# A change to a kernel

A Trainium2 kernel in raw Bass. Each change is traced through the code before it is run; then its result is given, and at the end why.

## The inputs

From the reference program:

~~~python
kernel_name = 'mk_seq_preln_d1_jaxref_r4_9e2440'
~~~

The reference program's inputs, by name, type and shape:

~~~text
L0_attn_x: float32 [2, 1024, 512]
L0_attn_wq: float32 [512, 512]
L0_attn_wk: float32 [512, 128]
L0_attn_wv: float32 [512, 128]
L0_attn_wo: float32 [512, 512]
L0_ffn_gate_W_packed: int32 [4096, 256]
L0_ffn_gate_scales: float32 [4096, 16]
L0_ffn_up_W_packed: int32 [4096, 256]
L0_ffn_up_scales: float32 [4096, 16]
L0_ffn_down_W_packed: int32 [512, 2048]
L0_ffn_down_scales: float32 [512, 128]
~~~

## The kernel

This version passes the check below. Parts that the changes do not touch are left out, as marked.

~~~python
from contextlib import ExitStack
import concourse.bass as bass
import numpy as np
from concourse import mybir
F32 = mybir.dt.float32
F32R = mybir.dt.float32r
BF16 = mybir.dt.bfloat16
FP8 = mybir.dt.float8e5
I32 = mybir.dt.int32
U32 = mybir.dt.uint32
ALU = mybir.AluOpType
ACT = mybir.ActivationFunctionType
AX_X = mybir.AxisListType.X
P = 128
B, T, D = 2, 1024, 512
HEADS, KV_HEADS, HD = 16, 4, 32
REP = HEADS // KV_HEADS
KV = KV_HEADS * HD
MLP, QBLOCK = 4096, 32
TILES = B * T // P
QT_TILES = T // P
DC = D // P
BANK = 512
EPS = 1e-5
MASKED = -1e30
VW = 2 * HD + 1
GELU_C, GELU_A = 0.7978845608028654, 0.044715
GROUP = 2 * P
GROUPS = MLP // GROUP
CHUNKS = B * T // BANK
WORDS = D // 2 * GROUP // P
CODE_SCALE = float(2 ** 14)
class Slots:
    def __init__(self, count, period, first, lag):
        self.count, self.period, self.first, self.lag = count, period, first, lag
    def run(self, eng, emit):
        loops = (self.count - self.first) // self.period
        for j in range(self.first):
            emit(0, j)
        with eng.Fori(0, loops) as k:
            for j in range(self.first, self.first + self.period):
                emit(k, j)
        for j in range(self.first, self.count + self.lag - loops * self.period):
            emit(loops, j)
    def live(self, k, j):
        return not isinstance(k, int) or 0 <= self.period * k + j < self.count
def wait(eng, sem, value):
    if not isinstance(value, int) or value > 0:
        eng.wait_ge(sem, value)
def block_kernel(nc, x_in, wq_in, wk_in, wv_in, wo_in, rope_in, codes_in, scales_in, out):
    with ExitStack() as ctx:
        def sem(name):
            return ctx.enter_context(nc.semaphore(name))
        def in_scope(scope):
            return lambda name, cols, dt=F32: scope.enter_context(nc.sbuf_tensor(name, [P, cols], dt))
        sb = in_scope(ctx)
        x_res = sb("x_res", TILES * D)
        ident = sb("ident", P)
        ident_bf = sb("ident_bf", P, BF16)
        causal = sb("causal", P, BF16)
# ... lines 61 to 65 left out
        minus_half = sb("minus_half", 1)
        xn = [sb(f"xn{r}", D) for r in range(2)]
        lhs_hi = [sb(f"lhs_hi{r}", D, F32R) for r in range(2)]
        lhs_lo = [sb(f"lhs_lo{r}", D, F32R) for r in range(2)]
        neg_part = [sb(f"neg_part{r}", REP * 2) for r in range(2)]
        neg_max = sb("neg_max", REP)
        max_parts = [sb(f"max_parts{r}", REP * 2, F32R) for r in range(2)]
        inv_sum = [sb(f"inv_sum{r}", REP) for r in range(2)]
        with ExitStack() as scope_c:
            sb = in_scope(scope_c)
            q_nat = sb("q_nat", KV_HEADS * TILES * P)
            wo_hi = sb("wo_hi", DC * D, F32R)
            wo_lo = sb("wo_lo", DC * D, F32R)
            attn = [sb(f"attn{r}", D) for r in range(2)]
            with ExitStack() as scope_ab:
                sb = in_scope(scope_ab)
                v_nat = sb("v_nat", KV_HEADS * TILES * HD)
                k_stack = sb("k_stack", KV_HEADS * TILES * P, F32R)
                with ExitStack() as scope_a:
                    sb = in_scope(scope_a)
                    W = D + 2 * KV
# ... lines 87 to 96 left out
                wo_raw = sb("wo_raw", DC * D)
                k_blocks = sb("k_blocks", T, F32R)
                v_blocks = sb("v_blocks", QT_TILES * VW, F32R)
                probs = [sb(f"probs{r}", BANK) for r in range(4)]
                probs_hi = [sb(f"probs_hi{r}", BANK, F32R) for r in range(4)]
                probs_lo = [sb(f"probs_lo{r}", BANK, F32R) for r in range(4)]
                out_t = [sb(f"out_t{r}", BANK) for r in range(2)]
                part_hi = [sb(f"part_hi{r}", P) for r in range(2)]
                part_lo = [sb(f"part_lo{r}", P) for r in range(2)]
                q_parts = [sb(f"q_parts{r}", REP * 4 * HD, F32R) for r in range(2)]
                q_stack = [sb(f"q_stack{r}", REP * P, F32R) for r in range(4)]
            with ExitStack() as scope_d:
                sb = in_scope(scope_d)
                xt_hi = sb("xt_hi", DC * B * T, F32R)
                xt_lo = sb("xt_lo", DC * B * T, F32R)
                wg_hi, wg_lo = [None, None], [None, None]
                wg_hi[0] = sb("wg_hi0", 6 * WORDS, F32R)
                wg_lo[0] = sb("wg_lo0", 6 * WORDS, F32R)
# ... lines 115 to 119 left out
        sb = in_scope(ctx)
# ... lines 121 to 125 left out
        psum = ctx.enter_context(nc.psum_tensor("psum", [P, 8 * BANK], F32))
        def bank(n, cols=BANK, at=0):
            return psum[:, n * BANK + at:n * BANK + at + cols]
        x_in_dma = [sem("x_in_dma0"), sem("x_in_dma1")]
# ... lines 130 to 137 left out
        b_q_hi, b_q_parts, b_qt_ps, b_qt_sb = sem("b_q_hi"), sem("b_q_parts"), sem("b_qt_ps"), sem("b_qt_sb")
        b_by_query, b_part_max, b_max, b_max_hi, b_max_parts, b_mt_ps, b_mt_sb = (sem("b_" + n) for n in (
            "by_query", "part_max", "max", "max_hi", "max_parts", "mt_ps", "mt_sb"))
        b_by_key, b_exp, b_pv = sem("b_by_key"), sem("b_exp"), sem("b_pv")
# ... lines 142 to 157 left out
        def wait_apart(eng, sem, value):
            wait(eng, sem, value)
            if not isinstance(value, int):
                eng.sem_inc(passed[eng.engine])
        def f32(ap):
            return ap.bitcast(F32)
        def by_g(ap, cols):
            return ap.rearrange("p (g c) -> p g c", g=KV_HEADS, c=cols)
        A = Slots(TILES, period=4, first=6, lag=4)
        def x_tile(t):
            return x_res[:, bass.ds(t * D, D)]
        PAIR_CHUNKS = QT_TILES * (QT_TILES + 1) // 2
        UNITS = KV_HEADS * B * QT_TILES
        BS = Slots(KV_HEADS * B * PAIR_CHUNKS, period=PAIR_CHUNKS, first=10, lag=7)
        FIRST_CHUNK = [i * (i + 1) // 2 for i in range(QT_TILES + 1)]
        def chunk(k, j):
            c = j % PAIR_CHUNKS
            i = max(i for i in range(QT_TILES) if FIRST_CHUNK[i] <= c)
            pair = k + j // PAIR_CHUNKS
            return pair, i, c - FIRST_CHUNK[i], QT_TILES * pair + i, PAIR_CHUNKS * k + j
        def unit_ahead(pair, i, ahead):
            pair, i = pair + (i + ahead) // QT_TILES, (i + ahead) % QT_TILES
            u = QT_TILES * pair + i
            return None if isinstance(u, int) and u >= UNITS else (pair, i, u)
        def n_parts(i):
            return -(-(i + 1) * P // BANK)
        PARTS_BEFORE = [REP * sum(n_parts(a) for a in range(i)) for i in range(QT_TILES + 1)]
        def parts(pair, i):
            at = [(h, c) for h in range(REP) for c in range(n_parts(i))]
            return [(PARTS_BEFORE[-1] * pair + PARTS_BEFORE[i] + n, n % 2, h, c, c * BANK,
                     min((i + 1) * P - c * BANK, BANK)) for n, (h, c) in enumerate(at)]
        def parts_ahead(pair, i, kb):
            if not (unit := unit_ahead(pair, i, 2)):
                return None, []
            p = parts(*unit[:2])
            return unit, p[len(p) * kb // (i + 1):len(p) * (kb + 1) // (i + 1)]
        C = Slots(TILES, period=2, first=6, lag=4)
        GROUP_ITEMS = CHUNKS * 2
        DS = Slots(GROUPS * GROUP_ITEMS, period=2 * GROUP_ITEMS, first=GROUP_ITEMS, lag=2)
        PIECE_AT = {2: 0, 4: 1, 6: 2}
        def piece(k, j):
            if j % GROUP_ITEMS in PIECE_AT and DS.live(k, j + GROUP_ITEMS):
                m = PIECE_AT[j % GROUP_ITEMS]
                g = j // GROUP_ITEMS + 1
                return m, g % 2, 6 * k + 3 * g + m
            return None
        def columns(buf, m):
            return buf[:, m * 2 * WORDS:(m + 1) * 2 * WORDS]
        CONSTS_A = 13
        def half_count(k, j):
            return PAIR_CHUNKS // 2 * k + j // 2 + 1
        block = ctx.enter_context(nc.Block())
        @block.sync
        def _(sp):
# ... lines 212 to 218 left out
            sp.dma_start(wo_raw[:].rearrange("p (c n) -> p c n", c=DC),
                         wo_in.rearrange("(c p) n -> p c n", p=P)).then_inc(wo_dma, 16)
            sp.wait_ge(b_out, KV_HEADS * TILES)
            sp.wait_ge(wo_lo_done, 1)
            def load_group(g):
                sp.dma_start(codes[:], codes_in[bass.ds(g, 1), :, :].rearrange("g p w -> (g p) w")
                             ).then_inc(codes_dma, 16)
                sp.dma_start(scales[:], scales_in[bass.ds(g, 1), :, :].rearrange("g s w -> (g s) w").unsqueeze(1)
                             .broadcast_to([P // 16, 16, 3 * WORDS])).then_inc(scales_dma, 16)
# ... lines 228 to 238 left out
        def _(pool):
            passed[pool.engine] = waits_of_pool
            pool.memset(minus_half[:], -0.5).then_inc(consts, 1)
            pool.memset(ident[:], 0.0).then_inc(consts, 1)
            pool.memset(ident_bf[:], 0.0).then_inc(consts, 1)
            pool.memset(causal[:], 0.0).then_inc(consts, 1)
            pool.memset(causal_t[:], 0.0).then_inc(consts, 1)
            for r in range(2):
                first = by_g(k_parts[r][:], P)[:, :, 0:HD]
                pool.memset(f32(first), 0.0).then_inc(consts, 1)
            pool.wait_ge(consts, 7)
            for r in range(2):
# ... lines 251 to 257 left out
            pool.affine_select(out=causal_t3, in_=causal_t3, compare_op=ALU.is_ge, fill=MASKED, base=0,
                               pattern=[[0, REP], [1, P]], channel_multiplier=-1).then_inc(consts, 1)
            def inverse_deviation(t, r, mean_sem, veps_sem, rstd_sem):
                wait_apart(pool, mean_sem, t + 1)
                pool.tensor_scalar(var_eps[:, r:r + 1], mean_var[:, 2 * r + 1:2 * r + 2], EPS, None,
                                   ALU.add).then_inc(veps_sem, 1)
                pool.wait_ge(veps_sem, t + 1)
                pool.tensor_tensor(rstd[:, r:r + 1], var_eps[:, r:r + 1], minus_half[:],
                                   ALU.pow).then_inc(rstd_sem, 1)
# ... lines 267 to 297 left out
            for r in range(2):
                pool.memset(f32(q_parts[r][:].rearrange("p (h c) -> p h c", h=REP)[:, :, 0:HD]), 0.0).then_inc(consts, 1)
            v_ones = v_blocks[:].rearrange("p (b c) -> p b c", b=QT_TILES)[:, :, VW - 1:VW]
            pool.memset(f32(v_ones), 1.0).then_inc(consts, 1)
            pool.wait_ge(consts, CONSTS_A + 3)
            def query_parts(pair, i, u):
                wait_apart(pool, b_qt_ps, u - 1)
                slots = q_parts[i % 2][:].rearrange("p (h s d) -> p h s d", h=REP, s=4)
                q_in = q_nat[:, bass.ds(u * P, P)].rearrange("p (h d) -> p h d", h=REP)
                pool.tensor_copy(slots[:, :, 1::2, :], q_in.unsqueeze(2).broadcast_to([P, REP, 2, HD])
                                 ).then_inc(b_q_hi, 1)
                wait_apart(pool, b_q_hi, u + 1)
                pool.tensor_tensor(slots[:, :, 2, :], q_in, f32(slots[:, :, 1, :]),
                                   ALU.subtract).then_inc(b_q_parts, 1)
            def pair_block(pair, kb):
                n = QT_TILES * pair + kb
                pool.tensor_copy(k_blocks[:, kb * P:(kb + 1) * P], k_stack[:, bass.ds(pair * T + kb * P, P)]
                                 ).then_inc(b_k_block, 1)
                v_in = v_nat[:, bass.ds(pair * QT_TILES * HD + kb * HD, HD)]
                v_hi = v_blocks[:, kb * VW:kb * VW + HD]
                pool.tensor_copy(v_hi, v_in).then_inc(b_v_hi, 1)
                wait_apart(pool, b_v_hi, n + 1)
                pool.tensor_tensor(v_blocks[:, kb * VW + HD:kb * VW + 2 * HD], v_in, f32(v_hi),
                                   ALU.subtract).then_inc(b_v_block, 1)
            for i in range(2):
                query_parts(0, i, i)
            for kb in range(QT_TILES):
                pair_block(0, kb)
            for i in range(2, 4):
                query_parts(0, i, i)
            def slot_b(k, j):
                if BS.live(k, j):
                    pair, i, kb, u, n = chunk(k, j)
                    if kb == 0 and (unit := unit_ahead(pair, i, 4)):
                        query_parts(*unit)
                if BS.live(k, j - 1) and j % 2 == 1:
                    r = (j - 1) % 4
                    n = PAIR_CHUNKS * k + j - 1
                    pool.wait_ge(b_hi[0], half_count(k, j - 1))
                    pool.tensor_tensor(probs_lo[r][:], probs[r][:], f32(probs_hi[r][:]),
                                       ALU.subtract).then_inc(b_lo[0], 1)
                if BS.live(k, j - 4):
                    pair, i, kb, u, n = chunk(k, j - 4)
                    if i == QT_TILES - 1 and unit_ahead(pair, i, 1):
                        wait_apart(pool, b_pv, n + 1)
                        pair_block(pair + 1, kb)
                if BS.live(k, j - 7):
                    pair, i, kb, u, n = chunk(k, j - 7)
                    if kb == i:
                        wait_apart(pool, b_scaled, u + 1)
                        pool.tensor_tensor(q_nat[:, bass.ds(u * P, P)], part_hi[i % 2][:], part_lo[i % 2][:],
                                           ALU.add).then_inc(b_out, 1)
            BS.run(pool, slot_b)
            pool.wait_ge(b_out, KV_HEADS * TILES)
            def weights_low(m, buf, n):
                pool.wait_ge(d_w_hi, n + 1)
                pool.tensor_tensor(columns(wg_lo[buf], m), w_full[:], f32(columns(wg_hi[buf], m)),
                                   ALU.subtract).then_inc(d_w_lo, 1)
            for m in range(3):
                weights_low(m, 0, m)
            def slot_c(k, j):
                t = 2 * k + j
                if C.live(k, j):
                    wait_apart(pool, c_at_ps, t - 1)
                    pool.tensor_copy(by_g(attn[j % 2][:], P),
                                     q_nat[:].rearrange("p (g c) -> p g c", g=KV_HEADS)[:, :, bass.ds(t * P, P)]
                                     ).then_inc(c_attn, 1)
                if C.live(k, j - 2):
                    inverse_deviation(t - 2, j % 2, c_mean, c_veps, c_rstd)
            C.run(pool, slot_c)
            def slot_d(k, j):
                s = DS.period * k + j
                if p := piece(k, j):
                    weights_low(*p)
                if DS.live(k, j):
                    pool.wait_ge(d_y_hi, s + 1)
                    pool.tensor_tensor(act_lo[j % 4][:], y_buf[j % 2][:], f32(act_hi[j % 4][:]),
                                       ALU.subtract).then_inc(d_y_lo, 1)
            DS.run(pool, slot_d)
        @block.scalar
        def _(act):
            w3 = w_raw[:].rearrange("p (c n) -> p c n", c=DC)
            for src, at, n in ((wq_in, 0, D), (wk_in, D, KV), (wv_in, D + KV, KV)):
                act.dma_start(w3[:, :, at:at + n], src.rearrange("(c p) n -> p c n", p=P)).then_inc(w_dma, 16)
            for b in range(B):
                act.dma_start(rope[:].rearrange("p (b n c) -> p b n c", b=B, n=QT_TILES)[:, b],
                              rope_in.rearrange("(n p) c -> p n c", p=P)).then_inc(rope_dma, 16)
            act.wait_ge(w_dma, 48)
            act.activation(w_hi[:], w_raw[:], ACT.Copy).then_inc(w_hi_done, 1)
            def slot_a(k, j):
                t = A.period * k + j
                if A.live(k, j - 1):
                    r = (j - 1) % 2
                    act.wait_ge(a_xt_ps, t)
                    wait(act, a_qkv_ps, t - 2)
                    act.activation(lhs_hi[r][:], bank(r), ACT.Copy).then_inc(a_xt_hi, 1)
                if A.live(k, j - 4):
                    act.wait_ge(a_kt_ps, t - 3)
                    act.activation(by_g(k_stack[:], B * T)[:, :, bass.ds((t - 4) * P, P)],
                                   by_g(bank(6 + j % 2), P), ACT.Copy).then_inc(a_kt_sb, 1)
                if A.live(k, j - 2):
                    r = j % 2
                    act.wait_ge(a_qkv_ps, t - 1)
                    wait(act, a_rope, t - 3)
                    act.activation(by_g(v_nat[:], TILES * HD)[:, :, bass.ds((t - 2) * HD, HD)],
                                   by_g(bank(3 + 2 * r, KV, KV), HD), ACT.Copy)
                    act.activation(qk_raw[r][:], psum[:, (2 + 2 * r) * BANK:(2 + 2 * r) * BANK + D + KV],
                                   ACT.Copy).then_inc(a_qkv_sb, 1)
            A.run(act, slot_a)
            act.wait_ge(wo_dma, 16)
            act.activation(wo_hi[:], wo_raw[:], ACT.Copy).then_inc(wo_hi_done, 1)
            def queries_out(pair, i, u):
                act.wait_ge(b_qt_ps, u + 1)
                wait(act, b_by_key, PAIR_CHUNKS * (pair - (i < 4)) + FIRST_CHUNK[(i - 4) % 8 + 1])
                act.activation(q_stack[i % 4][:], bank(5), ACT.Copy).then_inc(b_qt_sb, 1)
            def maxima_out(pair, i, u):
                act.wait_ge(b_mt_ps, u + 1)
                act.activation(q_stack[i % 4][0:2, :], psum[0:2, 5 * BANK:6 * BANK], ACT.Copy).then_inc(b_mt_sb, 1)
            for i in range(3):
                queries_out(0, i, i)
            maxima_out(0, 0, 0)
            def slot_b(k, j):
                if BS.live(k, j):
                    pair, i, kb, u, n = chunk(k, j)
                    act.wait_ge(b_by_key, n + 1)
                    wait(act, b_pv, n - 3)
                    act.activation(probs[j % 4][:], bank(2 + j % 2), ACT.Exp).then_inc(b_exp, 1)
                    if kb == 0 and (unit := unit_ahead(pair, i, 1)):
                        maxima_out(*unit)
                    if j % 2 == 0:
                        act.wait_ge(b_exp, n + 1)
                        act.activation(probs_hi[j % 4][:], probs[j % 4][:], ACT.Copy).then_inc(b_hi[0], 1)
                    if kb == i and (unit := unit_ahead(pair, i, 3)):
                        queries_out(*unit)
                if BS.live(k, j - 4):
                    pair, i, kb, u, n = chunk(k, j - 4)
                    if kb == i:
                        act.wait_ge(b_pv, n + 1)
                        wait(act, b_out_ps, u - 1)
                        act.activation(out_t[i % 2][0:VW, :], bank(4 + 3 * (i % 2))[0:VW, :],
                                       ACT.Copy).then_inc(b_out_sb, 1)
            BS.run(act, slot_b)
            def weights_high(m, buf, n):
                act.wait_ge(d_w, n + 1)
                act.activation(columns(wg_hi[buf], m), w_full[:], ACT.Copy).then_inc(d_w_hi, 1)
            for m in range(3):
                weights_high(m, 0, m)
            def slot_c(k, j):
                t = 2 * k + j
                if C.live(k, j - 1):
                    r = (j - 1) % 2
                    act.wait_ge(c_at_ps, t)
                    wait(act, c_proj, t - 2)
                    act.activation(lhs_hi[r][:], bank(r), ACT.Copy).then_inc(c_at_hi, 1)
                if C.live(k, j - 4):
                    act.wait_ge(c_xt_ps, t - 3)
                    act.activation(xt_hi[:].rearrange("p (c t) -> p c t", c=DC)[:, :, bass.ds((t - 4) * P, P)],
                                   bank(4 + j % 2).rearrange("p (c t) -> p c t", c=DC),
                                   ACT.Copy).then_inc(c_xt_hi, 1)
            C.run(act, slot_c)
            def slot_d(k, j):
# ... lines 459 to 466 left out
                if p := piece(k, j):
                    wait(act, d_down, DS.period * k + j // GROUP_ITEMS * GROUP_ITEMS)
                    weights_high(*p)
                if DS.live(k, j):
                    act.wait_ge(d_y, s + 1)
                    wait(act, d_down, s - 3)
                    act.activation(act_hi[j % 4][:], y[:], ACT.Copy).then_inc(d_y_hi, 1)
            DS.run(act, slot_d)
        @block.vector
        def _(dve):
            passed[dve.engine] = waits_of_dve
            def moments(t, r, r4, stats_sem, mean_sem):
                st = stats[:, 6 * r:6 * r + 6]
                dve.bn_stats(st, x_tile(t)).then_inc(stats_sem, 1)
                wait_apart(dve, stats_sem, t + 1)
                dve.bn_aggr(mean_var[:, 2 * r4:2 * r4 + 2], st).then_inc(mean_sem, 1)
            def normalise(t, r, r4, xn_sem):
                dve.tensor_scalar(xn[r][:], x_tile(t), mean_var[:, 2 * r4:2 * r4 + 1], rstd[:, r4:r4 + 1],
                                  ALU.subtract, ALU.mult).then_inc(xn_sem, 1)
            def slot_a(k, j):
# ... lines 487 to 498 left out
                if A.live(k, j - 3):
# ... lines 500 to 502 left out
                    for i, (at, n) in enumerate(((0, HEADS), (D, KV_HEADS))):
                        for which, dst in enumerate((by_cos[r], by_sin[r])):
                            table = rope[:, bass.ds((t - 3) * 4 * HD + (2 * i + which) * HD, HD)]
                            last = dve.tensor_tensor(
                                dst[:, at:at + n * HD].rearrange("p (h d) -> p h d", d=HD),
                                qk_raw[r][:, at:at + n * HD].rearrange("p (h d) -> p h d", d=HD),
                                table.unsqueeze(1).broadcast_to([P, n, HD]), ALU.mult)
                    last.then_inc(a_rope, 1)
                if A.live(k, j - 1):
                    r = (j - 1) % 2
                    dve.wait_ge(a_xt_hi, t)
                    dve.tensor_tensor(lhs_lo[r][:], bank(r), f32(lhs_hi[r][:]), ALU.subtract).then_inc(a_xt_lo, 1)
            A.run(dve, slot_a)
            dve.wait_ge(wo_hi_done, 1)
            dve.tensor_tensor(wo_lo[:], wo_raw[:], f32(wo_hi[:]), ALU.subtract).then_inc(wo_lo_done, 1)
            def part_maxima(pair, i, u, pieces):
                for n, r, h, c, at, keys in pieces:
                    dve.wait_ge(b_by_query, n + 1)
                    dve.tensor_reduce(neg_part[i % 2][:, 2 * h + c:2 * h + c + 1], bank(r, keys), axis=AX_X,
                                      op=ALU.max, negate=True).then_inc(b_part_max, 1)
                if pieces and pieces[-1][2] == REP - 1 and pieces[-1][3] == n_parts(i) - 1:
                    dve.wait_ge(b_part_max, pieces[-1][0] + 1)
                    each = neg_part[i % 2][:].rearrange("p (h c) -> p h c", h=REP)[:, :, 0:n_parts(i)]
                    dve.tensor_reduce(neg_max[:], each, axis=AX_X, op=ALU.min).then_inc(b_max, 1)
                    dve.wait_ge(b_max, u + 1)
                    wait(dve, b_mt_ps, u - 1)
                    both = max_parts[i % 2][:].rearrange("p (h s) -> p h s", h=REP)
                    dve.tensor_copy(both[:, :, 0], neg_max[:]).then_inc(b_max_hi, 1)
                    dve.wait_ge(b_max_hi, u + 1)
                    dve.tensor_tensor(both[:, :, 1], neg_max[:], f32(both[:, :, 0]),
                                      ALU.subtract).then_inc(b_max_parts, 1)
            for i in range(2):
                part_maxima(0, i, i, parts(0, i))
            def slot_b(k, j):
                if BS.live(k, j):
                    pair, i, kb, u, n = chunk(k, j)
                    unit, pieces = parts_ahead(pair, i, kb)
                    if unit:
                        part_maxima(*unit, pieces)
                if BS.live(k, j - 1) and j % 2 == 0:
                    r = (j - 1) % 4
                    dve.wait_ge(b_exp, PAIR_CHUNKS * k + j)
                    dve.tensor_copy(probs_hi[r][:], probs[r][:]).then_inc(b_hi[1], 1)
                    dve.wait_ge(b_hi[1], half_count(k, j - 1))
                    dve.tensor_tensor(probs_lo[r][:], probs[r][:], f32(probs_hi[r][:]),
                                      ALU.subtract).then_inc(b_lo[1], 1)
                if BS.live(k, j - 6):
                    pair, i, kb, u, n = chunk(k, j - 6)
                    if kb == i:
                        out3 = bank(6, REP * VW).rearrange("p (h c) -> p h c", h=REP)
                        inv = inv_sum[i % 2]
                        dve.wait_ge(b_out_ps, u + 1)
                        dve.reciprocal(inv[:], out3[:, :, VW - 1]).then_inc(b_inv, 1)
                        dve.wait_ge(b_inv, u + 1)
                        wait(dve, b_out, u - 1)
                        inv3 = inv[:].unsqueeze(2).broadcast_to([P, REP, HD])
                        for dst, at in ((part_hi, 0), (part_lo, HD)):
                            last = dve.tensor_tensor(dst[i % 2][:].rearrange("p (h d) -> p h d", h=REP),
                                                     out3[:, :, at:at + HD], inv3, ALU.mult)
                        last.then_inc(b_scaled, 1)
            BS.run(dve, slot_b)
            def unpack(m, n, group_count):
# ... lines 565 to 582 left out
                for nibble in range(2):
                    last = dve.scalar_tensor_tensor(w_full[:, nibble * WORDS:(nibble + 1) * WORDS],
                                                    value[:, 2 * nibble, :], CODE_SCALE,
                                                    scales[:, m * WORDS:(m + 1) * WORDS], ALU.mult, ALU.mult)
                last.then_inc(d_w, 1)
            for m in range(3):
                unpack(m, m, 16)
# ... lines 590 to 634 left out
        def _(pe):
            pe.wait_ge(consts, CONSTS_A)
            pe.wait_ge(w_lo_done, 1)
            def split_product(dst, lhs, rhs, first=True, last=True, n=DC):
                for c in range(n):
                    for q, (a, b) in enumerate(((0, 0), (0, 1), (1, 0))):
                        mm = pe.matmul(dst, lhs(a, c), rhs(b, c), start=first and c == 0 and q == 0,
                                       stop=last and c == n - 1 and q == 2)
                return mm
            def slot_a(k, j):
# ... lines 645 to 652 left out
                if A.live(k, j - 2):
# ... lines 654 to 657 left out
                    for dst, at, n in ((bank(2 + 2 * r), 0, D), (bank(3 + 2 * r, 2 * KV), D, 2 * KV)):
                        mm = split_product(
                            dst, lambda a, c: (lhs_hi, lhs_lo)[a][r][:, c * P:(c + 1) * P],
                            lambda b, c: (w_hi, w_lo)[b][:, c * W + at:c * W + at + n])
                    mm.then_inc(a_qkv_ps, 1)
                if A.live(k, j - 4):
                    r = j % 2
                    pe.wait_ge(a_k_parts, t - 3)
                    wait(pe, a_kt_sb, t - 5)
                    for g in range(KV_HEADS):
                        tr = pe.transpose(bank(6 + r, P, g * P), f32(k_parts[r][:, g * P:(g + 1) * P]), ident[:])
                    tr.then_inc(a_kt_ps, 1)
            A.run(pe, slot_a)
            pe.wait_ge(a_kt_sb, TILES)
            def queries(pair, i, u):
                pe.wait_ge(b_q_parts, u + 1)
                wait(pe, b_qt_sb, u)
                wait(pe, b_mt_sb, 0 if isinstance(u, int) and u < 3 else u - 1)
                for h in range(REP):
                    tr = pe.transpose(bank(5, P, h * P), f32(q_parts[i % 2][:, h * P:(h + 1) * P]), ident[:])
                tr.then_inc(b_qt_ps, 1)
            def maxima(pair, i, u):
                pe.wait_ge(b_max_parts, u + 1)
                if isinstance(u, int):
                    pe.wait_ge(b_qt_sb, min(max(u + 2, 3), UNITS))
                else:
                    pe.wait_ge(b_qt_sb, u + 2)
                for h in range(REP):
                    tr = pe.transpose(psum[0:2, 5 * BANK + h * P:5 * BANK + (h + 1) * P],
                                      f32(max_parts[i % 2][:, 2 * h:2 * h + 2]), ident[:])
                tr.then_inc(b_mt_ps, 1)
            def scores_by_query(pair, i, u, pieces):
                for n, r, h, c, at, keys in pieces:
                    if n is pieces[0][0]:
                        pe.wait_ge(b_qt_sb, u + 1)
                    wait(pe, b_part_max, n - 1)
                    diagonal = at + keys == (i + 1) * P
                    mm = pe.matmul(bank(r, keys), q_stack[i % 4][:, h * P:(h + 1) * P],
                                   k_stack[:, bass.ds(pair * T + at, keys)], start=True, stop=not diagonal)
                    if diagonal:
                        mm = pe.matmul(bank(r, P, keys - P), ident_bf[:], causal[:], start=False, stop=True)
                    mm.then_inc(b_by_query, 1)
            for i in range(3):
                queries(0, i, i)
            for i in range(2):
                scores_by_query(0, i, i, parts(0, i))
            maxima(0, 0, 0)
            def slot_b(k, j):
                if BS.live(k, j):
                    pair, i, kb, u, n = chunk(k, j)
                    if kb == 0:
                        pe.wait_ge(b_mt_sb, u + 1)
                    if kb == i:
                        pe.wait_ge(b_k_block, QT_TILES * pair + kb + 1)
                    wait(pe, b_exp, n - 1)
                    mm = pe.matmul(bank(2 + j % 2), k_blocks[:, kb * P:(kb + 1) * P], q_stack[i % 4][:],
                                   start=True, stop=kb != i)
                    if kb == i:
                        mm = pe.matmul(bank(2 + j % 2), ident_bf[:], causal_t[:], start=False, stop=True)
                    mm.then_inc(b_by_key, 1)
                    unit, pieces = parts_ahead(pair, i, kb)
                    if unit:
                        scores_by_query(*unit, pieces)
                if BS.live(k, j - 3):
                    pair, i, kb, u, n = chunk(k, j - 3)
                    if kb == 0:
                        wait(pe, b_out_sb, u - 1)
                    if kb == i:
                        pe.wait_ge(b_v_block, QT_TILES * pair + kb + 1)
                    r = (j - 3) % 4
                    pe.wait_ge(b_lo[r % 2], half_count(k, j - 3))
                    for q, part in enumerate((probs_hi, probs_lo)):
                        mm = pe.matmul(bank(4 + 3 * (i % 2))[0:VW, :], v_blocks[:, kb * VW:(kb + 1) * VW], part[r][:],
                                       start=kb == 0 and q == 0, stop=kb == i and q == 1)
                    mm.then_inc(b_pv, 1)
                if BS.live(k, j):
                    pair, i, kb, u, n = chunk(k, j)
                    if kb == 0 and (unit := unit_ahead(pair, i, 1)):
                        maxima(*unit)
                    if kb == i and (unit := unit_ahead(pair, i, 3)):
                        queries(*unit)
                if BS.live(k, j - 5):
                    pair, i, kb, u, n = chunk(k, j - 5)
                    if kb == i:
                        pe.wait_ge(b_out_sb, u + 1)
                        wait(pe, b_scaled, u)
                        for h in range(REP):
                            tr = pe.transpose(bank(6, VW, h * VW), out_t[i % 2][0:VW, h * P:(h + 1) * P],
                                              ident[0:VW, 0:VW])
                        tr.then_inc(b_out_ps, 1)
            BS.run(pe, slot_b)
            pe.wait_ge(wo_lo_done, 1)
            pe.wait_ge(b_out, KV_HEADS * TILES)
            def slot_c(k, j):
                t = 2 * k + j
# ... lines 753 to 759 left out
                if C.live(k, j - 2):
# ... lines 761 to 764 left out
                    mm = split_product(bank(2 + r), lambda a, c: (lhs_hi, lhs_lo)[a][r][:, c * P:(c + 1) * P],
                                       lambda b, c: (wo_hi, wo_lo)[b][:, c * D:(c + 1) * D])
                    mm.then_inc(c_proj, 1)
                if C.live(k, j - 4):
                    r = j % 2
# ... lines 770 to 778 left out
            def slot_d(k, j):
                s = DS.period * k + j
                if DS.live(k, j):
                    g, chunk, half = j // GROUP_ITEMS, j // 2 % CHUNKS, j % 2
                    wait(pe, d_y, s - 1)
                    for m, done in ((0, d_gate), (1, d_up)):
                        if j % GROUP_ITEMS == 0:
                            pe.wait_ge(d_w_lo, 6 * k + 3 * g + m + 1)
                        split_product(
# ... lines 788 to 791 left out
                            lambda b, c: (xt_hi, xt_lo)[b][:, c * B * T + chunk * BANK:
                                                           c * B * T + (chunk + 1) * BANK]).then_inc(done, 1)
                if DS.live(k, j - 2):
                    i = j - 2
# ... lines 796 to 800 left out
                    for n in range(4):
                        if half == 0:
                            wait(pe, d_acc, 4 * (DS.period // 2 * k + i // 2 - 1) + n + 1)
                        mm = split_product(
                            bank(4 + n), lambda a, c: (act_hi, act_lo)[a][i % 4][:, n * P:(n + 1) * P],
                            lambda b, c: columns((wg_hi, wg_lo)[b][g % 2], 2)[:, half * WORDS:(half + 1) * WORDS],
                            first=half == 0, last=half == 1, n=1)
                    mm.then_inc(d_down, 1)
            DS.run(pe, slot_d)
def rope_tables():
    freqs = (1.0 / np.float32(10000.0) ** (np.arange(0, HD, 2, dtype=np.float32) / np.float32(HD))).astype(np.float32)
    angle = np.arange(T, dtype=np.float32)[:, None] * freqs[None, :]
    cos, sin = np.cos(angle), np.sin(angle)
    q = np.concatenate([cos, cos, sin, -sin], axis=1)
    return np.concatenate([q, q / np.float32(np.sqrt(HD))], axis=1).astype(np.float32)
def kernel(**inputs):
# ... lines 817 to 819 left out
    pair, blocks = P, GROUP // QBLOCK
# ... lines 821 to 835 left out
    args = [nc.dram_tensor(f"in_{n}", v.shape, mybir.dt.from_np(v.dtype), kind="ExternalInput").ap()
            for n, v in arrays.items()]
    out = nc.dram_tensor("out", (B * T, D), F32, kind="ExternalOutput").ap()
# ... lines 839 to 842 left out
~~~

## The check

Each version is built for the chip and then run in the instruction-level simulator with its race detector on. The run must end, and the outputs must be finite and agree with the reference within bounds. A version can fail by a data race, a semaphore race, a deadlock, NaN or inf, wrong values, a read of memory that it has not written, or a refusal by the build. The simulator fills memory that was never written with NaN and refuses most reads of bytes that still belong to an earlier tile.

## Change 1, to the kernel above

~~~diff
--- before.py
+++ after.py
@@ -31,11 +31,11 @@
 WORDS = D // 2 * GROUP // P
 CODE_SCALE = float(2 ** 14)
 class Slots:
-    def __init__(self, count, period, first, lag):
-        self.count, self.period, self.first, self.lag = count, period, first, lag
+    def __init__(self, count, period, first, lag, lead=0):
+        self.count, self.period, self.first, self.lag, self.lead = count, period, first, lag, lead
     def run(self, eng, emit):
         loops = (self.count - self.first) // self.period
-        for j in range(self.first):
+        for j in range(-self.lead, self.first):
             emit(0, j)
         with eng.Fori(0, loops) as k:
             for j in range(self.first, self.first + self.period):
@@ -69,7 +69,7 @@
         lhs_lo = [sb(f"lhs_lo{r}", D, F32R) for r in range(2)]
         neg_part = [sb(f"neg_part{r}", REP * 2) for r in range(2)]
         neg_max = sb("neg_max", REP)
-        max_parts = [sb(f"max_parts{r}", REP * 2, F32R) for r in range(2)]
+        max_parts = [sb(f"max_parts{r}", REP * 2, F32R) for r in range(4)]
         inv_sum = [sb(f"inv_sum{r}", REP) for r in range(2)]
         with ExitStack() as scope_c:
             sb = in_scope(scope_c)
@@ -104,7 +104,7 @@
                 part_hi = [sb(f"part_hi{r}", P) for r in range(2)]
                 part_lo = [sb(f"part_lo{r}", P) for r in range(2)]
                 q_parts = [sb(f"q_parts{r}", REP * 4 * HD, F32R) for r in range(2)]
-                q_stack = [sb(f"q_stack{r}", REP * P, F32R) for r in range(4)]
+                q_stack = [sb(f"q_stack{r}", REP * P, F32R) for r in range(QT_TILES)]
             with ExitStack() as scope_d:
                 sb = in_scope(scope_d)
                 xt_hi = sb("xt_hi", DC * B * T, F32R)
@@ -168,29 +168,42 @@
             return x_res[:, bass.ds(t * D, D)]
         PAIR_CHUNKS = QT_TILES * (QT_TILES + 1) // 2
         UNITS = KV_HEADS * B * QT_TILES
-        BS = Slots(KV_HEADS * B * PAIR_CHUNKS, period=PAIR_CHUNKS, first=10, lag=7)
+        BS = Slots(KV_HEADS * B * PAIR_CHUNKS, period=PAIR_CHUNKS, first=10, lag=7, lead=22)
+        LEAD_PARTS, LEAD_QUERIES, LEAD_QUERIES_SB = 20, 17, 16
+        LEAD_BY_QUERY, LEAD_MAXIMA, LEAD_MAXIMA_SB = 14, 4, 3
         FIRST_CHUNK = [i * (i + 1) // 2 for i in range(QT_TILES + 1)]
         def chunk(k, j):
             c = j % PAIR_CHUNKS
             i = max(i for i in range(QT_TILES) if FIRST_CHUNK[i] <= c)
             pair = k + j // PAIR_CHUNKS
             return pair, i, c - FIRST_CHUNK[i], QT_TILES * pair + i, PAIR_CHUNKS * k + j
-        def unit_ahead(pair, i, ahead):
-            pair, i = pair + (i + ahead) // QT_TILES, (i + ahead) % QT_TILES
-            u = QT_TILES * pair + i
-            return None if isinstance(u, int) and u >= UNITS else (pair, i, u)
+        def unit_at(k, j):
+            if not BS.live(k, j):
+                return None
+            pair, i, kb, u, _ = chunk(k, j)
+            return (pair, i, u) if kb == 0 else None
+        def units_before(k, j):
+            if isinstance(k, int):
+                j = min(j, PAIR_CHUNKS * (UNITS // QT_TILES - k))
+                if PAIR_CHUNKS * k + j <= 0:
+                    return 0
+            return chunk(k, j - 1)[3] + 1
         def n_parts(i):
             return -(-(i + 1) * P // BANK)
-        PARTS_BEFORE = [REP * sum(n_parts(a) for a in range(i)) for i in range(QT_TILES + 1)]
-        def parts(pair, i):
-            at = [(h, c) for h in range(REP) for c in range(n_parts(i))]
-            return [(PARTS_BEFORE[-1] * pair + PARTS_BEFORE[i] + n, n % 2, h, c, c * BANK,
-                     min((i + 1) * P - c * BANK, BANK)) for n, (h, c) in enumerate(at)]
-        def parts_ahead(pair, i, kb):
-            if not (unit := unit_ahead(pair, i, 2)):
-                return None, []
-            p = parts(*unit[:2])
-            return unit, p[len(p) * kb // (i + 1):len(p) * (kb + 1) // (i + 1)]
+        def pieces_of(i):
+            out = []
+            for c in range(n_parts(i)):
+                keys = min((i + 1) * P - c * BANK, BANK)
+                heads = min(REP, BANK // keys)
+                out += [(range(h, h + heads), c, c * BANK, keys) for h in range(0, REP, heads)]
+            return out
+        PIECES_BEFORE = [sum(len(pieces_of(a)) for a in range(i)) for i in range(QT_TILES + 1)]
+        def pieces_at(k, j):
+            if not BS.live(k, j):
+                return None, [], False
+            pair, i, kb, u, _ = chunk(k, j)
+            p = [(PIECES_BEFORE[-1] * pair + n, n % 2, *rest) for n, rest in enumerate(pieces_of(i), PIECES_BEFORE[i])]
+            return (pair, i, u), p[len(p) * kb // (i + 1):len(p) * (kb + 1) // (i + 1)], kb == i
         C = Slots(TILES, period=2, first=6, lag=4)
         GROUP_ITEMS = CHUNKS * 2
         DS = Slots(GROUPS * GROUP_ITEMS, period=2 * GROUP_ITEMS, first=GROUP_ITEMS, lag=2)
@@ -319,17 +332,11 @@
                 wait_apart(pool, b_v_hi, n + 1)
                 pool.tensor_tensor(v_blocks[:, kb * VW + HD:kb * VW + 2 * HD], v_in, f32(v_hi),
                                    ALU.subtract).then_inc(b_v_block, 1)
-            for i in range(2):
-                query_parts(0, i, i)
-            for kb in range(QT_TILES):
-                pair_block(0, kb)
-            for i in range(2, 4):
-                query_parts(0, i, i)
             def slot_b(k, j):
-                if BS.live(k, j):
-                    pair, i, kb, u, n = chunk(k, j)
-                    if kb == 0 and (unit := unit_ahead(pair, i, 4)):
-                        query_parts(*unit)
+                if unit := unit_at(k, j + LEAD_PARTS):
+                    query_parts(*unit)
+                if isinstance(k, int) and -QT_TILES <= PAIR_CHUNKS * k + j < 0:
+                    pair_block(0, PAIR_CHUNKS * k + j + QT_TILES)
                 if BS.live(k, j - 1) and j % 2 == 1:
                     r = (j - 1) % 4
                     n = PAIR_CHUNKS * k + j - 1
@@ -338,7 +345,7 @@
                                        ALU.subtract).then_inc(b_lo[0], 1)
                 if BS.live(k, j - 4):
                     pair, i, kb, u, n = chunk(k, j - 4)
-                    if i == QT_TILES - 1 and unit_ahead(pair, i, 1):
+                    if i == QT_TILES - 1 and BS.live(k, j - 4 + PAIR_CHUNKS):
                         wait_apart(pool, b_pv, n + 1)
                         pair_block(pair + 1, kb)
                 if BS.live(k, j - 7):
@@ -408,27 +415,23 @@
             act.activation(wo_hi[:], wo_raw[:], ACT.Copy).then_inc(wo_hi_done, 1)
             def queries_out(pair, i, u):
                 act.wait_ge(b_qt_ps, u + 1)
-                wait(act, b_by_key, PAIR_CHUNKS * (pair - (i < 4)) + FIRST_CHUNK[(i - 4) % 8 + 1])
-                act.activation(q_stack[i % 4][:], bank(5), ACT.Copy).then_inc(b_qt_sb, 1)
+                act.activation(q_stack[i][:], bank(5), ACT.Copy).then_inc(b_qt_sb, 1)
             def maxima_out(pair, i, u):
                 act.wait_ge(b_mt_ps, u + 1)
-                act.activation(q_stack[i % 4][0:2, :], psum[0:2, 5 * BANK:6 * BANK], ACT.Copy).then_inc(b_mt_sb, 1)
-            for i in range(3):
-                queries_out(0, i, i)
-            maxima_out(0, 0, 0)
+                act.activation(q_stack[i][0:2, :], psum[0:2, 5 * BANK:6 * BANK], ACT.Copy).then_inc(b_mt_sb, 1)
             def slot_b(k, j):
+                if unit := unit_at(k, j + LEAD_MAXIMA_SB):
+                    maxima_out(*unit)
+                if unit := unit_at(k, j + LEAD_QUERIES_SB):
+                    queries_out(*unit)
                 if BS.live(k, j):
                     pair, i, kb, u, n = chunk(k, j)
                     act.wait_ge(b_by_key, n + 1)
                     wait(act, b_pv, n - 3)
                     act.activation(probs[j % 4][:], bank(2 + j % 2), ACT.Exp).then_inc(b_exp, 1)
-                    if kb == 0 and (unit := unit_ahead(pair, i, 1)):
-                        maxima_out(*unit)
                     if j % 2 == 0:
                         act.wait_ge(b_exp, n + 1)
                         act.activation(probs_hi[j % 4][:], probs[j % 4][:], ACT.Copy).then_inc(b_hi[0], 1)
-                    if kb == i and (unit := unit_ahead(pair, i, 3)):
-                        queries_out(*unit)
                 if BS.live(k, j - 4):
                     pair, i, kb, u, n = chunk(k, j - 4)
                     if kb == i:
@@ -515,30 +518,29 @@
             A.run(dve, slot_a)
             dve.wait_ge(wo_hi_done, 1)
             dve.tensor_tensor(wo_lo[:], wo_raw[:], f32(wo_hi[:]), ALU.subtract).then_inc(wo_lo_done, 1)
-            def part_maxima(pair, i, u, pieces):
-                for n, r, h, c, at, keys in pieces:
+            def row_maxima(unit, its_pieces, last):
+                pair, i, u = unit
+                for n, r, heads, c, at, keys in its_pieces:
                     dve.wait_ge(b_by_query, n + 1)
-                    dve.tensor_reduce(neg_part[i % 2][:, 2 * h + c:2 * h + c + 1], bank(r, keys), axis=AX_X,
-                                      op=ALU.max, negate=True).then_inc(b_part_max, 1)
-                if pieces and pieces[-1][2] == REP - 1 and pieces[-1][3] == n_parts(i) - 1:
-                    dve.wait_ge(b_part_max, pieces[-1][0] + 1)
+                    dve.tensor_reduce(
+                        neg_part[i % 2][:].rearrange("p (h c) -> p h c", h=REP)[:, heads.start:heads.stop, c],
+                        bank(r, len(heads) * keys).rearrange("p (h k) -> p h k", h=len(heads)), axis=AX_X,
+                        op=ALU.max, negate=True).then_inc(b_part_max, 1)
+                if last:
+                    dve.wait_ge(b_part_max, its_pieces[-1][0] + 1)
                     each = neg_part[i % 2][:].rearrange("p (h c) -> p h c", h=REP)[:, :, 0:n_parts(i)]
                     dve.tensor_reduce(neg_max[:], each, axis=AX_X, op=ALU.min).then_inc(b_max, 1)
                     dve.wait_ge(b_max, u + 1)
-                    wait(dve, b_mt_ps, u - 1)
-                    both = max_parts[i % 2][:].rearrange("p (h s) -> p h s", h=REP)
+                    wait(dve, b_mt_ps, u - 3)
+                    both = max_parts[i % 4][:].rearrange("p (h s) -> p h s", h=REP)
                     dve.tensor_copy(both[:, :, 0], neg_max[:]).then_inc(b_max_hi, 1)
                     dve.wait_ge(b_max_hi, u + 1)
                     dve.tensor_tensor(both[:, :, 1], neg_max[:], f32(both[:, :, 0]),
                                       ALU.subtract).then_inc(b_max_parts, 1)
-            for i in range(2):
-                part_maxima(0, i, i, parts(0, i))
             def slot_b(k, j):
-                if BS.live(k, j):
-                    pair, i, kb, u, n = chunk(k, j)
-                    unit, pieces = parts_ahead(pair, i, kb)
-                    if unit:
-                        part_maxima(*unit, pieces)
+                unit, its_pieces, last = pieces_at(k, j + LEAD_BY_QUERY)
+                if unit:
+                    row_maxima(unit, its_pieces, last)
                 if BS.live(k, j - 1) and j % 2 == 0:
                     r = (j - 1) % 4
                     dve.wait_ge(b_exp, PAIR_CHUNKS * k + j)
@@ -669,39 +671,34 @@
                     tr.then_inc(a_kt_ps, 1)
             A.run(pe, slot_a)
             pe.wait_ge(a_kt_sb, TILES)
-            def queries(pair, i, u):
+            def queries(pair, i, u, maxima_before):
                 pe.wait_ge(b_q_parts, u + 1)
                 wait(pe, b_qt_sb, u)
-                wait(pe, b_mt_sb, 0 if isinstance(u, int) and u < 3 else u - 1)
+                wait(pe, b_mt_sb, maxima_before)
                 for h in range(REP):
                     tr = pe.transpose(bank(5, P, h * P), f32(q_parts[i % 2][:, h * P:(h + 1) * P]), ident[:])
                 tr.then_inc(b_qt_ps, 1)
-            def maxima(pair, i, u):
+            def maxima(pair, i, u, queries_before):
                 pe.wait_ge(b_max_parts, u + 1)
-                if isinstance(u, int):
-                    pe.wait_ge(b_qt_sb, min(max(u + 2, 3), UNITS))
-                else:
-                    pe.wait_ge(b_qt_sb, u + 2)
+                wait(pe, b_qt_sb, queries_before)
+                wait(pe, b_mt_sb, u)
                 for h in range(REP):
                     tr = pe.transpose(psum[0:2, 5 * BANK + h * P:5 * BANK + (h + 1) * P],
-                                      f32(max_parts[i % 2][:, 2 * h:2 * h + 2]), ident[:])
+                                      f32(max_parts[i % 4][:, 2 * h:2 * h + 2]), ident[:])
                 tr.then_inc(b_mt_ps, 1)
-            def scores_by_query(pair, i, u, pieces):
-                for n, r, h, c, at, keys in pieces:
-                    if n is pieces[0][0]:
-                        pe.wait_ge(b_qt_sb, u + 1)
+            def scores_by_query(unit, its_pieces):
+                pair, i, u = unit
+                for n, r, heads, c, at, keys in its_pieces:
+                    pe.wait_ge(b_qt_sb, u + 1)
                     wait(pe, b_part_max, n - 1)
                     diagonal = at + keys == (i + 1) * P
-                    mm = pe.matmul(bank(r, keys), q_stack[i % 4][:, h * P:(h + 1) * P],
-                                   k_stack[:, bass.ds(pair * T + at, keys)], start=True, stop=not diagonal)
-                    if diagonal:
-                        mm = pe.matmul(bank(r, P, keys - P), ident_bf[:], causal[:], start=False, stop=True)
+                    for place, h in enumerate(heads):
+                        mm = pe.matmul(bank(r, keys, place * keys), q_stack[i][:, h * P:(h + 1) * P],
+                                       k_stack[:, bass.ds(pair * T + at, keys)], start=True, stop=not diagonal)
+                        if diagonal:
+                            mm = pe.matmul(bank(r, P, (place + 1) * keys - P), ident_bf[:], causal[:],
+                                           start=False, stop=True)
                     mm.then_inc(b_by_query, 1)
-            for i in range(3):
-                queries(0, i, i)
-            for i in range(2):
-                scores_by_query(0, i, i, parts(0, i))
-            maxima(0, 0, 0)
             def slot_b(k, j):
                 if BS.live(k, j):
                     pair, i, kb, u, n = chunk(k, j)
@@ -710,14 +707,14 @@
                     if kb == i:
                         pe.wait_ge(b_k_block, QT_TILES * pair + kb + 1)
                     wait(pe, b_exp, n - 1)
-                    mm = pe.matmul(bank(2 + j % 2), k_blocks[:, kb * P:(kb + 1) * P], q_stack[i % 4][:],
+                    mm = pe.matmul(bank(2 + j % 2), k_blocks[:, kb * P:(kb + 1) * P], q_stack[i][:],
                                    start=True, stop=kb != i)
                     if kb == i:
                         mm = pe.matmul(bank(2 + j % 2), ident_bf[:], causal_t[:], start=False, stop=True)
                     mm.then_inc(b_by_key, 1)
-                    unit, pieces = parts_ahead(pair, i, kb)
-                    if unit:
-                        scores_by_query(*unit, pieces)
+                unit, its_pieces, _ = pieces_at(k, j + LEAD_BY_QUERY)
+                if unit:
+                    scores_by_query(unit, its_pieces)
                 if BS.live(k, j - 3):
                     pair, i, kb, u, n = chunk(k, j - 3)
                     if kb == 0:
@@ -730,12 +727,10 @@
                         mm = pe.matmul(bank(4 + 3 * (i % 2))[0:VW, :], v_blocks[:, kb * VW:(kb + 1) * VW], part[r][:],
                                        start=kb == 0 and q == 0, stop=kb == i and q == 1)
                     mm.then_inc(b_pv, 1)
-                if BS.live(k, j):
-                    pair, i, kb, u, n = chunk(k, j)
-                    if kb == 0 and (unit := unit_ahead(pair, i, 1)):
-                        maxima(*unit)
-                    if kb == i and (unit := unit_ahead(pair, i, 3)):
-                        queries(*unit)
+                if unit := unit_at(k, j + LEAD_MAXIMA):
+                    maxima(*unit, units_before(k, j + LEAD_QUERIES))
+                if unit := unit_at(k, j + LEAD_QUERIES):
+                    queries(*unit, units_before(k, j + LEAD_MAXIMA + 1))
                 if BS.live(k, j - 5):
                     pair, i, kb, u, n = chunk(k, j - 5)
                     if kb == i:
~~~

### Trace

1. Hunks in order.
 - `Slots` gains `lead`; the prologue starts at `-self.lead`.
 - `max_parts` goes from 2 to 4 buffers; `q_stack` from 4 to `QT_TILES` = 8 (+8 KiB per partition).
 - `BS` gets `lead=22`, LEAD_* constants, and `unit_at`, `units_before`, `pieces_of`, `pieces_at`.
 - Pool: the query and block preamble moves into negative slots; the `pair_block` guard is reworded.
 - Scalar: `queries_out` loses its `b_by_key` wait; the two evacuations move to the head of the slot.
 - Vector: `row_maxima` reduces several heads per piece (banks 0, 1); `b_mt_ps` is awaited at `u - 3`.
 - Tensor: `queries`/`maxima` (bank 5) get counted waits; scores put several heads in one bank.

2. Space. Common scope: 32768 + 1024 (ident, ident_bf, causal) + 4 + 12288 (xn, lhs) + 64 + 16 + 128 + 32 = 46324. Scope c adds 53248, giving 99572; `v_nat` and `k_stack` add 40960, giving 140532. Phase B: 8192 + 4096 + 2080 + 24576 + 4096 + 2048 + 4096 + 16384 = 65568, total 206100 bytes. Lines 61 to 65 are left out; `causal_t` for 512 bf16 columns is 1024, the statistics about a hundred. About 207300 stands against about 212992 usable (208 KiB, per the Trainium skill's SBUF page). It fits unless the left-out lines hold several KiB.

3. Loop bounds. count = 288, loops = (288-10)//36 = 7. Prologue j = -22..9, loop j = 10..45 with k = 0..6, tail k = 7, j = 10..42. Inside the loop `live` is always True: the largest index is 216+45+20 = 281 < 288 and the smallest 10-7 = 3. In the prologue `0 <= period*k+j` masks negatives before `chunk` is called. A, C and DS keep lead 0.

4. Pieces. `pieces_of` gives 1, 2, 4, 4, 5, 6, 8, 8 for i = 0..7; sum 38, even, so `n % 2` keeps alternating across pairs. At i=4: four 512-key pieces, then one of 4 heads × 128. Is the last slice ever empty, so that `its_pieces[-1]` fails? At kb=i: i=2 takes 2..4, i=6 takes 6..8, the others take one. Never empty.

5. Several heads in one bank, each with `start=True`. The Trainium skill's PSUM page says such a start clears written-bits over the whole bank, not data. Does head 1's start spoil head 0? For i=1: head 0 writes columns 0..255, its mask accumulates on 128..255, and only then does head 1 start on 256..511. Head 0 gets no further accumulation, so its data stands. The mask column `(place + 1) * keys - P` lands on the diagonal block.

6. Reduction. Input is `[P, heads, keys]`, output `[:, heads.start:heads.stop, c]`, stride 2, `[P, heads]`: the same form as the `neg_max` reduction. Each (h, c) up to `n_parts(i)` is written before `each` reads it, behind `b_part_max`. Bank reuse: piece n waits `b_part_max >= n-1`, which is the reduction of n-2 in the same bank. `neg_max` is overwritten by u+1 only after a later piece's completion was awaited, so u's subtract is over. `neg_part[i % 2]` is reused behind `b_max`.

7. `max_parts[i % 4]`: u overwrites u-4; `wait(dve, b_mt_ps, u - 3)` means the maxima transposes 0..u-4 are done. Can it block? The closest case, i=4: the vector slot is S-10 = S(u-4), while the transpose of u-4 was issued at slot S(u-4)-4. Earlier, so no.

8. The removed `b_by_key` wait. Who orders `queries_out(u+8)` writing `q_stack[i]` after the reads of u? At scalar slot j the new unit starts at j+16, so the old one started at j-20 and ended by j-13. In slot j-1 the scalar engine passed `act.wait_ge(b_by_key, n + 1)` for chunk j-1. Matmuls complete in program order per the Trainium skill, so the by-key and score reads of the old unit are over. Closed by that wait.

9. Rows 0:2 of `q_stack[i]`: `maxima_out(u)` must follow all by-query reads of u. It waits `b_mt_ps`, which follows `b_max_parts`, which follows every `b_by_query` of u. By-key reads wait `b_mt_sb >= u+1` at kb=0.

10. Bank 5. In tensor slot j, `maxima` for the start at j+4 comes before `queries` for the start at j+17. Queries issued before the maxima have starts < j+17: `units_before(k, j + LEAD_QUERIES)`. Maxima issued before the queries have starts <= j+4: `units_before(k, j + LEAD_MAXIMA + 1)`. Trip: unit 0's maxima at slot -4 gives `units_before(0,13)` = starts 0,1,3,6,10 = 5, and queries 0..4 ran at -17,-16,-14,-11,-7. Unit 5's queries at slot -2 wait `b_mt_sb` for starts < 3, that is 2; maxima 0 and 1 ran at -4, -3. Tail: k=7 clamps j to 36, giving 64 = UNITS. With `b_qt_sb >= u` and `b_mt_sb >= u` every write follows every earlier read.

11. Cycles across engines, tensor slot t.
 - Maxima wait for `queries_out` of starts <= t+16, scalar slot <= t, ahead of its exp; that slot needs tensor slots t-1 and before.
 - Queries may wait for `maxima_out` of the start at t+4, scalar slot t+1 (starts 15 and 28 meet so). Scalar slot t needs by-key t, already issued, PV of chunk t-4 from tensor slot t-1, and queries from t-1. It advances.
 - Scores need `b_qt_sb` from scalar slot <= t-2.
 - Maxima need vector slot S+i-14 <= t-3.
 - By-key at kb=0 needs scalar slot t-3.

12. Pool. `query_parts` at S-20 waits for the transpose of u-2 at tensor slot S(u-2)-17. The tightest case, i=2, starts differ by 3: same slot t. Does tensor slot t need Pool slot t before its queries? PV of t-3 needs `b_lo[0]` from Pool slot t-2 at the latest; blocks come earlier. No cycle. For pair 0, `pair_block` runs at slots -8..-1, block kb before the diagonal at kb(kb+3)/2. For later pairs the guard gives j-4 = 28..35, pair k+1 <= 7; at k=7 it is dead, since 252+28+36 > 287.

13. First use of the enlarged region. The Pool waits that end phase A lie in left-out lines, but the order there is not advanced: queries still come first and blocks later. The first `q_stack` write waits `b_qt_ps`, from the tensor engine after `pe.wait_ge(a_kt_sb, TILES)`. Phase D loads visible here wait for `b_out` = 64, after all readers.

14. Weighing. No deadlock, uncovered access or illegal operand emerged. The riskiest new access is the unguarded `q_stack[i]` overwrite, closed by the previous slot's `b_by_key` wait; the bank 5 counts match the issue order. What is left is the space taken by unseen lines, with an apparent margin of about 5.5 KiB. The forecast is a pass.

Verdict before the run: it passes the check (chance of passing: 87 in 100).

### Result

The version passed the check.

## Why change 1 passed

A near version deadlocked:

~~~text
DeadlockException: Deadlock detected!
simulate(): machine quiescent with 36 timeline(s) still parked — deadlock:
  core 0 I-1381: parked on SemWait { wait: SyncWait { sync_type: semaphore, id: 135, ant_name: Some("b_mt_ps"), wait_mode: sem_ge_imm, wait_value: Some(1), wait_reg: None }, receive_overhead_ns: 8 }
  core 0 I-2714: parked on SemWait { wait: SyncWait { sync_type: semaphore, id: 135, ant_name: Some("b_mt_ps"), wait_mode: sem_ge_imm, wait_value: Some(1), wait_reg: None }, receive_overhead_ns: 7 }
[cut]
~~~

From that version to this one:

~~~diff
--- before.py
+++ after.py
@@ -70,5 +70,5 @@
         neg_part = [sb(f"neg_part{r}", REP * 2) for r in range(2)]
         neg_max = sb("neg_max", REP)
-        max_parts = [sb(f"max_parts{r}", REP * 2, F32R) for r in range(2)]
+        max_parts = [sb(f"max_parts{r}", REP * 2, F32R) for r in range(4)]
         inv_sum = [sb(f"inv_sum{r}", REP) for r in range(2)]
         with ExitStack() as scope_c:
@@ -416,5 +416,4 @@
             def queries_out(pair, i, u):
                 act.wait_ge(b_qt_ps, u + 1)
-                wait(act, b_by_key, PAIR_CHUNKS * (pair - 1) + FIRST_CHUNK[i + 1])
                 act.activation(q_stack[i][:], bank(5), ACT.Copy).then_inc(b_qt_sb, 1)
             def maxima_out(pair, i, u):
@@ -533,6 +532,6 @@
                     dve.tensor_reduce(neg_max[:], each, axis=AX_X, op=ALU.min).then_inc(b_max, 1)
                     dve.wait_ge(b_max, u + 1)
-                    wait(dve, b_mt_ps, u - 1)
-                    both = max_parts[i % 2][:].rearrange("p (h s) -> p h s", h=REP)
+                    wait(dve, b_mt_ps, u - 3)
+                    both = max_parts[i % 4][:].rearrange("p (h s) -> p h s", h=REP)
                     dve.tensor_copy(both[:, :, 0], neg_max[:]).then_inc(b_max_hi, 1)
                     dve.wait_ge(b_max_hi, u + 1)
@@ -686,5 +685,5 @@
                 for h in range(REP):
                     tr = pe.transpose(psum[0:2, 5 * BANK + h * P:5 * BANK + (h + 1) * P],
-                                      f32(max_parts[i % 2][:, 2 * h:2 * h + 2]), ident[:])
+                                      f32(max_parts[i % 4][:, 2 * h:2 * h + 2]), ident[:])
                 tr.then_inc(b_mt_ps, 1)
             def scores_by_query(unit, its_pieces):
~~~

The place most likely to break is the vector engine running 14 slots ahead while it recycles `max_parts`. The near version kept two buffers and `wait(dve, b_mt_ps, u - 1)`.

In the printed code, unit 2's last pieces, n = 5 and 6, fall in slot -9. After reducing them the vector engine waits for `b_mt_ps` >= 1, the transposes of unit 0. The tensor engine issues those at slot -4. Before that, at slot -6, piece n = 9 runs `wait(pe, b_part_max, n - 1)` and needs 8, while the stopped vector engine has given 7. Each waits for the other.

The message shows two instructions parked on `b_mt_ps` >= 1. They are likely that wait and unit 0's `act.wait_ge(b_mt_ps, u + 1)`; it names no engine.

With four buffers and `wait(dve, b_mt_ps, u - 3)`, value 1 is first needed at unit 4. Its last piece falls in slot 0, four slots after unit 0's maxima at slot -4. No later unit has a narrower gap (the fifth unit of each pair repeats it), so the tensor engine never needs a reduction queued behind the wait.

The rule comes from the code: a consumer wait must not precede, on its own engine, work that the producer needs first. The `b_by_key` wait dropped from `queries_out` was redundant there: the previous slot's `act.wait_ge(b_by_key, n + 1)` already covers the old unit.

On a chip. No chip run of this version is shown, and a pass in the simulator leaves that open.

The trace in hindsight. One count is short: step 3's largest index, 281, leaves out the Pool guard `BS.live(k, j - 4 + PAIR_CHUNKS)`, which reaches 216 + 35 + 36 = 287, still below 288, so its conclusion holds. Step 7 decided it: it compares the vector slot "S-10 = S(u-4)" for i=4 with maxima issued at S(u-4)-4, slots 0 and -4, which recounts correctly. It leaves out the return edge, the tensor engine's `wait(pe, b_part_max, n - 1)`, on which the near version stopped, and step 11 does not list it either; the conclusion still holds. Step 14 named the `q_stack[i]` overwrite as riskiest, whereas the near version's run points to the `max_parts` reuse. Step 8's closure of that overwrite recounts: the old unit ends by j-13. Step 2's total of 206100 bytes is right, but its remainder, and step 13's phase A order, rested on left-out lines; the pass settles both for the check.

To carry over. When a change makes one engine run further ahead, count, for each buffer it recycles, the slot of its reuse wait against the slot where the other engine signals, including that engine's own earlier waits on the first; where the signal needs work queued behind the wait, add buffers or move that work until it does not.
